# A change to a kernel

A Trainium2 kernel in raw Bass. Each change is traced through the code before it is run; then its result is given, and at the end why.

## The inputs

From the reference program:

~~~python
kernel_name = 'mk_flamingo_gated_d2_seqx_r8_c5c51d'
~~~

The reference program's inputs, by name, type and shape:

~~~text
x: float32 [128, 64, 128]
ctx_1024: float32 [128, 64, 128]
mask_1x1xSxS2_ik0: int32 [1, 1, 64, 64]
g_xattn: float32 [2]
g_ffn: float32 [2]
L0_xattn_Wq: float32 [128, 128]
L0_xattn_bq: float32 [128]
L0_xattn_Wk: float32 [128, 128]
L0_xattn_bk: float32 [128]
L0_xattn_Wv: float32 [128, 128]
L0_xattn_bv: float32 [128]
L0_xattn_Wo: float32 [128, 128]
L0_xattn_bo: float32 [128]
L0_ffn_gate_w: float32 [128, 4]
L0_ffn_gate_b: float32 [4]
L0_ffn_dp_w1: float32 [128, 64]
L0_ffn_dp_b1: float32 [64]
L0_ffn_dp_w2: float32 [64, 1]
L0_ffn_dp_b2: float32 [1]
L0_ffn_ew1: float32 [4, 128, 256]
L0_ffn_eb1: float32 [4, 256]
L0_ffn_ew2: float32 [4, 256, 128]
L0_ffn_eb2: float32 [4, 128]
L1_xattn_Wq: float32 [128, 128]
L1_xattn_bq: float32 [128]
L1_xattn_Wk: float32 [128, 128]
L1_xattn_bk: float32 [128]
L1_xattn_Wv: float32 [128, 128]
L1_xattn_bv: float32 [128]
L1_xattn_Wo: float32 [128, 128]
L1_xattn_bo: float32 [128]
L1_ffn_w1: float32 [512, 128]
L1_ffn_conv_w: float32 [512, 1, 3]
L1_ffn_conv_b: float32 [512]
L1_ffn_w2: float32 [128, 512]
~~~

## The kernel

This version passes the check below. Parts that the changes do not touch are left out, as marked.

~~~python
import math
import concourse.bass as bass
from concourse import mybir
from contextlib import ExitStack
F32 = mybir.dt.float32
BF16 = mybir.dt.bfloat16
F32R = mybir.dt.float32r
I32 = mybir.dt.int32
ALU = mybir.AluOpType
ACT = mybir.ActivationFunctionType
AX = mybir.AxisListType
P = 128
B, S, D = 128, 64, 128
H, HD = 16, 8
BT = P // S
T = B // BT
# ... lines 17 to 23 stand in the diff
G = 4
NG = T // G
GW = E + DPH
F = 512
FC = F // P
TAPS = 3
VW = HD + 1
LN_EPS = 1e-5
Q_EPS = 1e-5
SCALE = 1.0 / math.sqrt(HD)
NEG = 1e30
ROUND = 1.5 * 2.0 ** 23
C_ID, C_ONE, C_J, C_H, C_TIE, C_THR, C_POW, C_RND, C_EPS, C_NEG, C_ID2 = \
    0, 128, 256, 264, 266, 282, 285, 286, 287, 288, 289
C_ALL = 417
def build(nc, a, out):
    with ExitStack() as ctx:
        def sb(name, shape, dt=F32):
            return ctx.enter_context(nc.sbuf_tensor(name, shape, dt))
        def sem(name):
            return ctx.enter_context(nc.semaphore(name))
# ... lines 45 to 50 stand in the diff
        ones = const[:, C_ONE:C_ONE + P]
        ident16 = sb("ident16", [P, P], BF16)
        x_all = sb("x_all", [P, T * D])
        tg = sb("tg", [P, 4])
        graw = sb("graw", [P, 4])
        w_t = sb("w_t", [P, 2, 4, P])
        b_col = sb("b_col", [P, 2, 3])
        bo_row = sb("bo_row", [P, 2, P])
        w_v = w_t[:, :, 2, :].rearrange("p l (h w) -> p l h w", h=2)
        neg_mask = sb("neg_mask", [P, S], BF16)
# ... lines 61 to 98 left out
        vb = sb("vb", [P, 2, G * BT * NPAIR, 2, VW])
        smax = sb("smax", [P, H])
        prob = sb("prob", [P, 2, H * S])
        prob_t = sb("prob_t", [P, NPAIR, P])
        rden = sb("rden", [P, H])
        o_n = sb("o_n", [P, 2, P])
        o_t = sb("o_t", [P, P])
# ... lines 106 to 147 left out
        zeros = sb("zeros", [P, 2, BT])
        tap_hi = sb("tap_hi", [P, 2, S + 2, BT], F32R)
        tap_lo = sb("tap_lo", [P, 2, S + 2, BT], F32R)
# ... lines 151 to 157 left out
        names = """const_in w0_in w1_in b_in bo_in moe_w_in ffn_w_in g_in mask_in
# ... lines 159 to 163 left out
            p_tr p_copied pv_mm rden_done o_norm o_tr o_copied wo_mm bo_added x_attn
# ... lines 165 to 167 left out
            eb_mult eb_v eb_added y_mm y_v
# ... lines 169 to 175 left out
        def wait(eng, name, value):
            if isinstance(value, int) and value <= 0:
                return
            eng.wait_ge(s[name], value)
        def in_registers(eng, *values):
            for v in values:
                if not isinstance(v, int):
                    eng.compute_val(v)
        def lead_in(step, first, last, T=T, mod=2):
            for t in range(first, last + 1):
                step(t, t % mod, lambda k: 0 <= t + k < T)
        def run_tiles(eng, step, lead, lag, lo=2, T=T, first=None, before=(), body=2, mod=2):
            before = dict(before)
            n = (T - lead - lo) // body
            def straight(first, end):
                for t in range(first, end):
                    if t in before:
                        before[t]()
                    step(t, t % mod, lambda k: 0 <= t + k < T)
            straight(-lead if first is None else first, lo)
            if lo in before:
                before[lo]()
            with eng.Fori(0, n) as i:
                for k in range(body):
                    step(i * body + (lo + k), (lo + k) % mod, lambda k: True)
            straight(lo + body * n, T + lag)
        TILES8 = dict(body=8, mod=8, lo=8)
        def x_tile(t):
            return x_all[:, bass.ds(t * D, D)]
        def ln_stats(dve, t, par):
            wait(dve, "x_attn", T + t + 1)
            wait(dve, "ln_mv", t - 1)
            dve.bn_stats(ln_st[:, par, :], x_tile(t)).then_inc(s["ln"], 1)
# ... lines 209 to 214 left out
        def ln_rstd(pool, t, par):
# ... lines 216 to 220 left out
            step(ln_ve[:, par, :], ln_mv[:, par, 1:2], const[:, C_EPS:C_EPS + 1], ALU.add)
# ... lines 222 to 226 left out
        def ln_apply(act, t, par, free, free_at):
            wait(act, "ln_ready", LN_STEPS * (t + 1))
            wait(act, free, free_at)
            act.activation(xn[:, par, :], x_tile(t), ACT.Identity, bias=ln_nr[:, par, :],
# ... lines 231 to 242 left out
        def _(sp):
# ... lines 244 to 260 left out
            def later_weights():
                load(w_t[:, 1, :, :], a["w_attn"][1], "w1_in")
# ... lines 263 to 279 left out
            load(w_t[:, 0, :, :], a["w_attn"][0], "w0_in")
# ... lines 281 to 286 left out
            run_tiles(sp, attention0, 3, 0, T=NG, first=-1, before={2: later_weights})
            def attention1(u, par, has):
                if has(2):
                    load_ctx(1, u + 2, par)
            run_tiles(sp, attention1, 2, 0, T=NG)
            def store(t, par, has):
                wait(sp, "x_out", t + 1)
                sp.dma_start(out[bass.ds(t, 1)].rearrange("o p d -> p (o d)"), x_tile(t)).then_inc(stored, 16)
            run_tiles(sp, store, 0, 0)
            sp.wait_ge(stored, 16 * T)
        @block.gpsimd
        def _(pool):
            pool.memset(zeros[:], 0.0).then_inc(s["zero_set"], 1)
            pool.wait_ge(s["const_in"], 16)
            def group_rstd(n, gp):
# ... lines 302 to 306 left out
                stat(a_ve[:], a_mv[:, gp, :, 1], all_tiles(C_EPS), ALU.add)
# ... lines 308 to 313 left out
            def normalise_pair(n, t, j):
# ... lines 315 to 322 left out
                pool.tensor_tensor(a_xn[:, g, :], a_xn[:, g, :], per_tile(a_nr), ALU.add).then_inc(s["a_xn_ready"], G // 2)
            def expand_k(gp, h):
                pool.tensor_scalar(kj[:, gp, h, :], k_sb[:], const[:, C_J + h:C_J + h + 1], 0.0,
                                   ALU.mult, ALU.add).then_inc(s["kj_ready"], 1)
# ... lines 327 to 332 left out
            def attention(L):
                def step(t, k, has):
# ... lines 335 to 349 left out
                    if has(0):
                        wait(pool, "a_xn_ready", n + 1)
                        pool.tensor_tensor(x_tile(t), x_tile(t), bo_row[:, L, :], ALU.add)\
                            .then_inc(s["bo_added"], 1)
                return step
            def experts(u, par, has):
                def add_biases(k, j):
# ... lines 357 to 359 left out
                    pool.tensor_tensor(eb_acc[:, :, :], eb_t[:, j % 2, 0:2, :], eb_t[:, j % 2, 2:4, :], ALU.add)\
                        .then_inc(s["eb_v"], 1)
                    pool.wait_ge(s["eb_v"], 2 * t + 1)
                    pool.tensor_tensor(eb_sum[:], eb_acc[:, 0, :], eb_acc[:, 1, :], ALU.add)\
                        .then_inc(s["eb_v"], 1)
                    pool.wait_ge(s["eb_v"], 2 * t + 2)
                    pool.tensor_tensor(x_tile(t), x_tile(t), eb_sum[:], ALU.add).then_inc(s["eb_added"], 1)
# ... lines 367 to 369 left out
                if has(3):
# ... lines 371 to 377 left out
                    step(m_ve[:, 1 - par, :], m_mv[:, 1 - par, :, 1], all_tiles(C_EPS), ALU.add)
# ... lines 379 to 383 left out
                if has(0) and not has(1):
                    lead_in(attention1, -4, -1, mod=8)
# ... lines 386 to 388 left out
            def normalise_group(g, gp):
# ... lines 390 to 397 left out
                pool.tensor_tensor(m_xn[:], m_xn[:], per_tile(m_nr), ALU.add).then_inc(s["m_xn_ready"], G)
            def split_weights(half):
                pool.wait_ge(s["ew1_hi_done"], half + 1)
                c = slice(half * EC // 2, (half + 1) * EC // 2)
                e = slice(half * E // 2, (half + 1) * E // 2)
                pool.tensor_tensor(ew1_lo[:, c, :].rearrange("p c h -> p (c h)"), ew1[:, e, :].rearrange("p e h -> p (e h)"),
                                   ew1_hi[:, c, :].rearrange("p c h -> p (c h)"), ALU.subtract).then_inc(s["ew1_lo_done"], 1)
            attention1 = attention(1)
            def ternary(w, i):
                k = TERN_DVE + 3 * i
                pool.wait_ge(s["tern"], k)
                pool.tensor_scalar(w, w, f_s[:, 4 + i:5 + i], ROUND, ALU.mult, ALU.add).then_inc(s["tern"], 1)
                pool.wait_ge(s["tern"], k + 1)
                pool.tensor_scalar(w, w, -ROUND, 1.0, ALU.add, ALU.min).then_inc(s["tern"], 1)
                pool.wait_ge(s["tern"], k + 2)
                pool.tensor_scalar(w, w, -1.0, 0.0, ALU.max, ALU.add).then_inc(s["tern"], 1)
            def tap_scales():
                pool.wait_ge(s["tern"], 1)
                pool.tensor_scalar(f_cw[:], f_cw[:], f_s[:, 2:3], 0.0, ALU.mult, ALU.add).then_inc(s["cw_scaled"], 1)
# ... lines 417 to 428 left out
            run_tiles(pool, attention(0), 8, 0, first=0, before={
                T - 8: lambda: lead_in(experts, -3, -3, NG), T - 6: lambda: lead_in(experts, -2, -2, NG),
                T - 5: lambda: normalise_group(0, 0), T - 3: lambda: (normalise_group(1, 1), split_weights(0)),
                T - 2: lambda: split_weights(1)}, **TILES8)
            run_tiles(pool, experts, 3, 1, T=NG, first=-1, before={
                NG - 3: lambda: (lead_in(attention1, -8, -5, mod=8), ternary(f_w1[:], 0)),
                NG - 2: lambda: ternary(f_w2[:].rearrange("p c d -> p (c d)"), 1)})
            pool.wait_ge(s["setup_v"], 2)
            run_tiles(pool, attention1, 8, 0, first=0, before={
                1: tap_scales, 4: lambda: tap_weights(0), 6: lambda: tap_weights(1), 7: lambda: tap_weights(2)}, **TILES8)
            def ffn(t, par, has):
# ... lines 440 to 447 left out
                if has(-2):
# ... lines 449 to 452 left out
                    pool.tensor_scalar(q2[:, par, :], hact[:, par, :], sc_q[:, o, 1:2], ROUND, ALU.mult, ALU.add)\
                        .then_inc(s["q2_ready"], 1)
                if has(2):
# ... lines 456 to 458 left out
                    pool.tensor_scalar(xdq[:, par, :], q1[:], -ROUND, sc_i[:, o, 0:1], ALU.add, ALU.mult)\
# ... lines 460 to 462 left out
            run_tiles(pool, ffn, 4, 2, lo=4, first=-2, body=4)
        @block.scalar
        def _(act):
            act.wait_ge(s["zero_set"], 1)
            act.activation(tg[:], zeros[:].rearrange("p a b -> p (a b)"), ACT.Tanh).then_inc(s["tanh_done"], 1)
            def scale_wo(L):
                act.wait_ge(s["w0_in" if L == 0 else "w1_in"], 16)
                act.activation(w_t[:, L, 3, :], w_t[:, L, 3, :], ACT.Copy, scale=tg[:, L:L + 1])\
                    .then_inc(s["wo_scaled"], 1)
            def exponentials(n, p, half):
                wait(act, "sub_done", 2 * n + half + 1)
                v = prob[:, p, half * 512:(half + 1) * 512]
                act.activation(v, v, ACT.Exp, scale=SCALE).then_inc(s["exp_done"], 1)
            def copy_p(n, half):
# ... lines 477 to 488 stand in the diff
                act.activation(xn_t[:], src, ACT.Copy).then_inc(s["xn_copied"], G)
            def copy_k(L, src):
                act.activation(k_sb[:], src, ACT.Identity, bias=b_col[:, L, 1:2]).then_inc(s["k_ready"], G)
            def copy_q(L, gp, src):
                act.activation(q_sb[:, gp, :].rearrange("p (g b s) -> p g b s", g=G, b=BT),
                               src.rearrange("p (g s b) -> p g b s", g=G, b=BT),
                               ACT.Identity, bias=b_col[:, L, 0:1])\
                    .then_inc(s["q_ready"], G)
            def copy_v(gp, src):
                for h in range(2):
                    p = slice(h * S, (h + 1) * S)
                    act.activation(vb[p, gp, :, h, 0:HD], src[p].rearrange("p (g v) -> p g v", v=HD), ACT.Copy)\
                        .then_inc(s["v_ready"], G // 2)
            def attention(L, beside=()):
                beside = dict(beside)
# ... lines 504 to 519 stand in the diff
                        wait(act, "q_mm", f)
                        copy_xn(bank[FRONT])
                    if j == 0 and has(4):
                        f = n + 4
                        wait(act, "k_mm", f + G)
                        wait(act, "kj_ready", f)
                        copy_k(L, bank[FRONT])
                    if j == 1 and has(3):
                        f = n + 3
                        wait(act, "q_mm", f + G)
                        wait(act, "scores_mm", f - G)
                        copy_q(L, 1 - gpar, bank[FRONT])
                    if j == 2 and has(2):
# ... lines 533 to 535 left out
                        copy_v(1 - gpar, bank[FRONT])
                    if isinstance(t, int) and t in beside:
                        beside[t]()
                return step
            def bias_products(g, gp, j):
# ... lines 541 to 543 left out
                for e in range(E):
                    act.activation(eb_t[:, j % 2, e, :], eb2[:, e * P:(e + 1) * P], ACT.Copy,
# ... lines 546 to 554 left out
            def copy_mx(g, gp):
                wait(act, "mx_tr", g + 1)
                wait(act, "gate_mm", g)
                act.activation(mxt[:], bank[FRONT], ACT.Copy).then_inc(s["mx_copied"], 1)
                wait(act, "hid_mm", EC * (g - 1))
                act.activation(mx_hi[:, gp, :], bank[FRONT], ACT.Copy).then_inc(s["mx_hi_done"], 1)
            def normalise(g, gp):
                wait(act, "m_ready", 4 * (g + 1))
                wait(act, "mx_tr", g)
                for j in range(G):
                    act.activation(m_xn[:, j, :], x_tile(G * g + j), ACT.Identity,
                                   bias=m_nr[:, gp, j:j + 1], scale=m_rs[:, gp, j:j + 1])\
                        .then_inc(s["m_xn_ready"], 1)
            def experts(u, par, has):
# ... lines 569 to 582 left out
                if last:
                    lead_in(attention1, -5, -5, mod=8)
# ... lines 585 to 587 left out
                if last:
                    lead_in(attention1, -4, -4, mod=8)
# ... lines 590 to 592 left out
                if last:
                    lead_in(attention1, -3, -3, mod=8)
                if has(0):
                    bias_products(u, par, 1)
                if last:
                    lead_in(attention1, -2, -2, mod=8)
            def split_weights(half):
                act.wait_ge(s["moe_w_in"], 16 * MOE_LOADS)
                c = slice(half * EC // 2, (half + 1) * EC // 2)
                e = slice(half * E // 2, (half + 1) * E // 2)
                act.activation(ew1_hi[:, c, :].rearrange("p c h -> p (c h)"), ew1[:, e, :].rearrange("p e h -> p (e h)"),
# ... lines 604 to 616 stand in the diff
                copy_o(0, n)
                relu(0, 0, 5, bank[1])
                relu(0, 0, 6, bank[2])
                bias_products(0, 0, 0)
                bias_products(0, 0, 1)
            attention1 = attention(1, {T - 2: lambda: copy_xq(0, 0), T - 1: lambda: copy_xq(1, 1)})
            def first_groups():
                act.wait_ge(s["a_ready"], 4)
                for j in range(G):
                    act.activation(a_xn[:, j, :], x_tile(j), ACT.Identity, bias=a_nr[:, j:j + 1], scale=a_rs[:, j:j + 1])\
                        .then_inc(s["a_xn_ready"], 1)
                act.wait_ge(s["b_in"], 16)
                act.wait_ge(s["k_mm"], G)
                copy_k(0, bank[FRONT])
# ... lines 631 to 637 stand in the diff
                act.wait_ge(s["tanh_done"], 2)
                scale_wo(0)
                act.wait_ge(s["v_mm"], G)
                act.wait_ge(s["vb_set"], 3)
                copy_v(0, bank[OV])
                act.wait_ge(s["xn_tr"], 2 * G)
                copy_xn(bank[FRONT])
            first_groups()
            run_tiles(act, attention(0, {
                T - 5: lambda: copy_mx(0, 0), T - 2: lambda: relu(0, 0, 0, bank[FRONT])}), 5, 0, first=0, before={
                T - 4: lambda: split_weights(0), T - 3: lambda: split_weights(1)}, **TILES8)
            attention0_tail()
            scale_wo(1)
            run_tiles(act, experts, 2, 1, T=NG, first=1)
            lead_in(attention1, -1, -1, mod=8)
# ... lines 653 to 661 left out
            def copy_xq(t, par):
                wait(act, "xq_tr", t + 1)
                act.activation(x_t[:, par, :], bank[FRONT][:, 0:P], ACT.Copy)
                act.activation(shifted(tap_hi, par, 1), bank[FRONT][:, 0:P], ACT.Copy).then_inc(s["xhi_copied"], 1)
            def late_scale(t, par):
                wait(act, "sc_v", t + 5)
                wait(act, "x_out", t - 1)
                act.activation(sc_l[:, par:par + 1], sc_i[:, 1 - par, 1:2], ACT.Copy, scale=f_s[:, 6:7])\
                    .then_inc(s["sc_late"], 1)
            def ffn(t, par, has):
# ... lines 672 to 675 left out
                if has(-4):
                    wait(act, "q2_tr", t - 3)
                    wait(act, "out_mm", t - 5)
                    act.activation(q2t[:, par, :], bank[PT], ACT.Copy).then_inc(s["q2_copied"], 1)
# ... lines 680 to 685 left out
            def clear_edges():
                act.wait_ge(s["zero_set"], 1)
                for tap in (tap_hi, tap_lo):
                    for par in range(2):
                        act.activation(tap[:, par, 0:S + 2:S + 1, :], zeros[:], ACT.Copy).then_inc(s["edges_set"], 1)
            def copy_tap(k):
                act.wait_ge(s["tap_ready"], k + 1)
                act.activation(f_wk_hi[:, k, :], f_tap[:, k, :], ACT.Copy).then_inc(s["tap_copied"], 1)
            def copy_w2():
                act.wait_ge(s["tern"], TERN_DVE + 6)
                act.activation(f_w2t[:], f_w2[:], ACT.Copy).then_inc(s["w2t_copied"], 1)
            def normalise_tile(t):
# ... lines 698 to 709 stand in the diff
                silu(0, 0)
                copy_o(1, n)
                quantise(3, 1)
                normalise_tile(5)
                copy_xq(3, 1)
            run_tiles(act, attention1, 5, 0, first=0, before={
                T - 8: lambda: copy_tap(0), T - 7: lambda: copy_tap(1), T - 5: lambda: (copy_tap(2), normalise_tile(0)),
                T - 4: lambda: (clear_edges(), normalise_tile(1)), T - 3: lambda: (quantise(0, 0), normalise_tile(2)),
                T - 2: lambda: (quantise(1, 1), normalise_tile(3)), T - 1: copy_w2}, **TILES8)
            attention1_tail()
            run_tiles(act, ffn, 5, 5, lo=6, first=2, body=4)
        @block.vector
        def _(dve):
            def first_stats(u):
                dve.wait_ge(x_in[u], 16)
                for j in range(G):
                    dve.bn_stats(m_st[:, u, j, :], x_tile(G * u + j)).then_inc(s["a_ln"], 1)
# ... lines 727 to 739 left out
                    .then_inc(s["kj_ready"], 1)
            for par in range(2):
                dve.tensor_copy(vb[:, par, :, :, HD],
                                const[:, C_H:C_H + 2].unsqueeze(1).to_broadcast([P, G * BT * NPAIR, 2]))\
                    .then_inc(s["vb_set"], 1)
            def scale_bo(L):
                dve.tensor_scalar(bo_row[:, L, :], bo_row[:, L, :], tg[:, L:L + 1], None, ALU.mult)\
                    .then_inc(s["setup_v"], 1)
            def masks():
                dve.wait_ge(s["mask_in"], 16)
# ... lines 750 to 765 stand in the diff
                    .then_inc(s["o_norm"], 1)
            def attention(L):
# ... lines 768 to 775 stand in the diff
                        elif j == 0:
                            dve.wait_ge(x_in[1 - gpar], group_loads(t + 12, 1 - gpar))
                        wait(dve, "a_mean", n + 12)
                        if j == 0:
                            wait(dve, "a_ready", n + 12 - G)
                        dve.bn_stats(a_st[:, par, :], x_tile(t + 12)).then_inc(s["a_ln"], 1)
                        wait(dve, "a_ln", n + 13)
                    if has(0):
                        wait(dve, "scores_mm", n + 1)
                        wait(dve, "sub_done", 2 * n)
                        dve.tensor_reduce(smax[:].rearrange("p (r h) -> p r h", r=RH), sc, AX.X, ALU.max).then_inc(s["smax_done"], 1)
                    if has(12):
                        dve.bn_aggr(a_mv[:, 1 - gpar, j, :], a_st[:, par, :]).then_inc(s["a_mean"], 1)
                    if has(0):
                        wait(dve, "smax_done", n + 1)
                        wait(dve, "p_tr", 2 * (n - 1))
                        for half in range(2):
                            g = slice(2 * half, 2 * half + 2)
                            m = smax[:, half * 8:half * 8 + 8].rearrange("p (r h) -> p r h", r=2)
                            dve.tensor_tensor(
                                prob[:, par, half * 512:(half + 1) * 512].rearrange("p (r h k) -> p r h k", r=2, k=S),
                                sc[:, g], m.unsqueeze(3).to_broadcast([P, 2, JH, S]), ALU.subtract)\
# ... lines 798 to 803 stand in the diff
            def after(u, k):
                dve.wait_ge(s["gate_v"], GATE_STEPS * u + k)
            def per_tile(v, n):
                return v[:].unsqueeze(2).to_broadcast([P, G, n])
            lg = gl[:, :, 0:E]
            def gate_logits(u):
                wait(dve, "gate_mm", u + 1)
                wait(dve, "gate_done", u)
                gate(dve.tensor_tensor(gl[:], bank[FRONT][:, 0:G * GW].rearrange("p (g w) -> p g w", g=G),
                                       gate_b[:].unsqueeze(1).to_broadcast([P, G, GW]), ALU.add))
# ... lines 814 to 826 left out
            def gate_ties(u):
# ... lines 828 to 831 left out
                gate(dve.tensor_reduce(gz[:], gj[:], AX.X, ALU.add))
                after(u, 7)
                gate(dve.tensor_tensor(g_gt[:], g_gt[:], g_eq[:], ALU.add))
# ... lines 835 to 837 left out
            def gate_counts(u):
                after(u, 9)
                gate(dve.tensor_reduce(g_rank[:], g_gt[:], AX.X, ALU.add))
                after(u, 10)
                gate(dve.tensor_reduce(gk[:], gs3[:], AX.X, ALU.add))
# ... lines 843 to 849 left out
            def gate_sum(u):
                after(u, 14)
                gate(dve.tensor_reduce(g_sum[:], g_ew[:], AX.X, ALU.add))
# ... lines 853 to 855 left out
            def gate_weights(u, par):
                after(u, 16)
                wait(dve, "y_v", E * G * (u - 1))
# ... lines 859 to 862 left out
            def relu(u, par, c):
# ... lines 864 to 866 left out
                dve.tensor_scalar(hid[par][:, c, :], bank[c % 4], eb1[:, c:c + 1], 0.0, ALU.add, ALU.max)\
                    .then_inc(s["relu_v"], 1)
            def combine(g, gp, j, e):
                t = G * g + j
                src = x_tile(t) if e == 0 else y_acc[:, (e - 1) % 2, :]
                dst = x_tile(t) if e == E - 1 else y_acc[:, e % 2, :]
# ... lines 873 to 875 left out
                wait(dve, "y_v", E * t + e)
                dve.scalar_tensor_tensor(out=dst, in0=bank[6 + j % 2][:, e * P:(e + 1) * P],
                                         scalar=gwt[:, gp, j, e:e + 1], in1=src, op0=ALU.mult, op1=ALU.add)\
                    .then_inc(s["y_v"], 1)
# ... lines 880 to 882 left out
            def split_mx(g, gp):
                wait(dve, "mx_hi_done", g + 1)
                wait(dve, "hid_mm", EC * (g - 1))
                dve.tensor_tensor(mx_lo[:, gp, :], bank[FRONT], mx_hi[:, gp, :], ALU.subtract)\
                    .then_inc(s["mx_lo_done"], 1)
            def group_stats(g, gp):
                for j in range(G):
                    wait(dve, "x_attn", G * g + j + 1)
                    if j == 0:
                        wait(dve, "m_mean", G * (g - 1))
                    dve.bn_stats(m_st[:, gp, j, :], x_tile(G * g + j)).then_inc(s["m_ln"], 1)
# ... lines 894 to 949 left out
                ins.then_inc(s["tern"], 1)
            def weight_sum(i, w):
                dve.wait_ge(s["ffn_w_in"], 64)
                dve.tensor_reduce(f_s[:, i:i + 1], w, AX.X, ALU.add, apply_absolute_value=True).then_inc(s["ffn_sum"], 1)
            def weight_scales():
                dve.wait_ge(s["sum_mm"], 1)
                tern(dve.tensor_scalar(f_s[:, 2:4], bank[FRONT][:, G * GW:G * GW + 2], 1.0 / (F * D), Q_EPS,
                                       ALU.mult, ALU.max))
            def means(g):
                group_means_ready(g)
# ... lines 960 to 974 stand in the diff
                gate_weigh(0)
                gate_sum(0)
# ... lines 977 to 983 stand in the diff
                dve.wait_ge(s["tern"], 1)
                tern(dve.reciprocal(f_s[:, 4:6], f_s[:, 2:4]))
                tern(dve.tensor_scalar(f_s[:, 6:7], f_s[:, 3:4], tg[:, 3:4], None, ALU.mult))
                dve.wait_ge(s["tern"], TERN_DVE)
                dve.tensor_scalar(sc_f[:], ones[:, 0:2], 1.0 / 127.0, None, ALU.mult).then_inc(s["sc_set"], 1)
                dve.tensor_scalar(sc_m[:], ones[:, 0:2], 1.0, None, ALU.mult).then_inc(s["sc_set"], 1)
            def first_bias():
                dve.wait_ge(s["bo_in"], 16)
                dve.wait_ge(s["tanh_done"], 2)
                scale_bo(0)
            attention1 = attention(1)
            run_tiles(dve, attention(0), 12, 0, first=-4, before={
# ... lines 996 to 1002 left out
                T - 2: lambda: (gate_logits(0), weight_scales()), T - 1: lambda: gate_compare(0)}, **TILES8)
            attention0_tail()
            run_tiles(dve, experts, 3, 0, T=NG, first=1, before={
                NG - 4: lambda: (ffn_scales(), lead_in(attention1, -12, -9, mod=8)),
                NG - 3: lambda: lead_in(attention1, -8, -5, mod=8),
                NG - 1: lambda: lead_in(attention1, -4, -1, mod=8)})
# ... lines 1009 to 1011 left out
            lead_in(attention1, 0, 0, mod=8)
            combine_tile(*last, 2)
            combine_tile(*last, 3)
            def ffn(t, par, has):
# ... lines 1016 to 1022 left out
                if has(-5):
                    wait(dve, "out_mm", t - 4)
                    wait(dve, "sc_late", t - 4)
                    dve.scalar_tensor_tensor(out=x_tile(t - 5), in0=bank[6][:, 0:P], scalar=sc_l[:, o:o + 1],
                                             in1=x_tile(t - 5), op0=ALU.mult, op1=ALU.add).then_inc(s["x_out"], 1)
# ... lines 1028 to 1044 left out
                if has(0):
                    wait(dve, "conv_mm", t + 1)
                    wait(dve, "silu_done", t - 1)
                    dve.tensor_tensor(hpre[:, par, :], bank[par], f_cb[:], ALU.add).then_inc(s["hpre_done"], 1)
                if scales:
# ... lines 1050 to 1052 left out
                        wait(dve, "x_max", t + 4)
                    if has(1):
                        wait(dve, "xq_ready", t + 2)
                    if has(-3):
                        wait(dve, "sc_late", t - 2)
                    dve.scalar_tensor_tensor(out=sc_i[:, par, :], in0=sc_m[:], scalar=Q_EPS, in1=sc_f[:],
                                             op0=ALU.max, op1=ALU.mult).then_inc(s["sc_v"], 1)
                    dve.wait_ge(s["sc_v"], t + 4)
                    if not has(-1) and has(1):
                        wait(dve, "q1_done", t + 2)
# ... lines 1063 to 1076 stand in the diff
                T - 4: lambda: lead_in(ffn, -3, -3), T - 3: lambda: lead_in(ffn, -2, -2),
                T - 2: lambda: lead_in(ffn, -1, -1)}, **TILES8)
            attention1_tail()
            run_tiles(dve, ffn, 5, 5, lo=6, first=2, body=4)
        @block.tensor
        def _(pe):
            def tr(dst, src):
                return pe.transpose(dst, src, ident)
# ... lines 1085 to 1100 stand in the diff
                    for b in range(BT):
                        q = slice(b * S, (b + 1) * S)
                        last = pe.matmul(bank[OV][q, i * 2 * VW:(i + 1) * 2 * VW], prob_t[:, i, q],
                                         vb[:, k // G, v0 + b * NPAIR + i, :, :].rearrange("p h v -> p (h v)"),
                                         start=True, stop=True, skip_group_check=True)
# ... lines 1106 to 1116 stand in the diff
            def project_q(L, dst):
                pe.matmul(dst, w_t[:, L, 0, :], xn_t[:], start=True, stop=True).then_inc(s["q_mm"], G)
            def project_v(L, gp, dst):
                for i in range(G * BT):
                    for h in range(2):
                        last = pe.matmul(dst[h * S:(h + 1) * S, i * S:(i + 1) * S],
                                         ctx_t[:, gp, i * S:(i + 1) * S], w_v[:, L, h, :],
                                         start=True, stop=True, skip_group_check=True)
                last.then_inc(s["v_mm"], G)
            def attention(L, beside=()):
                beside = dict(beside)
                def step(t, k, has):
                    n = L * T + t
                    j, gpar, par = k % G, k // G, k % 2
                    if has(0):
# ... lines 1132 to 1140 left out
                                pe.matmul(bank[r][:, 0:SW].rearrange("p (h k) -> p h k", k=S), ident16[c, :],
                                          neg_mask[c, :].unsqueeze(1).to_broadcast([64, JH, S]),
                                          start=True, stop=False, skip_group_check=True)
                        for b in range(BT):
                            q = slice(b * S, (b + 1) * S)
                            g = slice(j * P + b * S, j * P + (b + 1) * S)
                            for r in range(RH):
                                c = slice(r * 32, r * 32 + 32)
                                last = pe.matmul(bank[r][q, 0:SW], q_sb[c, gpar, g], kj[c, gpar, :, g],
                                                 start=(L == 0), stop=True, skip_group_check=True)
# ... lines 1151 to 1160 stand in the diff
                        pe.wait_ge(ctx_ld[1 - gpar], group_loads(n + 4, 1 - gpar))
                        wait(pe, "xn_copied", n + 4 + G)
                        project_k(L, 1 - gpar, bank[FRONT])
                    if j == 1 and has(3):
                        wait(pe, "k_ready", n + 3 + G)
                        project_q(L, bank[FRONT])
                    if j == 2 and has(2):
                        wait(pe, "q_ready", n + 2 + G)
                        project_v(L, 1 - gpar, bank[FRONT])
                    if j == 3 and has(5):
                        f = n + 5
                        wait(pe, "a_xn_ready", f + G)
                        wait(pe, "v_ready", f)
# ... lines 1174 to 1183 stand in the diff
                    pe.matmul(bank[OV][:, 0:P], ident, ident, start=True, stop=True)
            def first_group_front():
                keep_busy(6)
                pe.wait_ge(s["w0_in"], 16)
                pe.wait_ge(ctx_ld[0], 16)
                project_k(0, 0, bank[FRONT])
                for j in range(G):
                    pe.wait_ge(s["a_xn_ready"], j + 1)
# ... lines 1192 to 1198 stand in the diff
                pe.wait_ge(s["k_ready"], G)
                for j in range(G):
                    last = tr(bank[FRONT][:, j * P:(j + 1) * P], a_xn[:, j, :])
                last.then_inc(s["xn_tr"], G)
            def y_tile(g, gpar, j):
                if j == 0:
                    wait(pe, "relu_a", len(RELU_A) * (g + 1))
                    wait(pe, "relu_v", len(RELU_V) * (g + 1))
                wait(pe, "y_v", E * (G * g + j - 1))
                for e in range(E):
# ... lines 1209 to 1223 left out
            def gate_mm(u):
                for j in range(G):
                    last = pe.matmul(bank[FRONT][:, j * GW:(j + 1) * GW], mxt[:, j * P:(j + 1) * P], gate_w[:],
                                     start=True, stop=True)
                last.then_inc(s["gate_mm"], 1)
            def transpose_mx(g):
                wait(pe, "m_xn_ready", G * (g + 1))
                wait(pe, "gate_v", GATE_STEPS * (g - 1) + 1)
                for j in range(G):
                    last = tr(bank[FRONT][:, j * P:(j + 1) * P], m_xn[:, j, :])
# ... lines 1234 to 1238 left out
            def experts(u, par, has):
# ... lines 1240 to 1253 left out
                else:
                    wait(pe, "gate_v", GATE_STEPS * u + 1)
                    lead_in(attention1, -5, -5, mod=8)
# ... lines 1257 to 1261 left out
                if not has(1):
                    lead_in(attention1, -4, -4, mod=8)
# ... lines 1264 to 1268 left out
                if not has(1):
                    lead_in(attention1, -3, -3, mod=8)
                if has(-1):
                    y_tile(u - 1, o, 3)
            def first_gate():
                mx_ready(0)
                pe.wait_ge(s["ffn_sum"], 2)
                pe.matmul(bank[FRONT][:, G * GW:G * GW + 2], ones, f_s[:, 0:2], start=True, stop=True)\
# ... lines 1277 to 1281 left out
            def first_hidden():
                pe.wait_ge(s["gate_v"], 1)
                pe.wait_ge(s["tern"], 1)
                pe.wait_ge(s["ew1_lo_done"], 1)
                hidden(0, 0, 0, bank[FRONT])
            def second_group():
                pe.wait_ge(s["relu_a"], 1)
                transpose_mx(1)
            def attention0_tail():
                n = T - 1
# ... lines 1292 to 1310 stand in the diff
            attention1 = attention(1, {T - 2: lambda: first_xq(), T - 1: lambda: second_xq()})
            first_group_front()
            run_tiles(pe, attention(0, {
                0: beside_first_scores,
                T - 5: first_group, T - 3: first_gate, T - 2: first_hidden, T - 1: second_group}), 5, 0, first=0, **TILES8)
            attention0_tail()
            pe.wait_ge(s["x_attn"], T)
            pe.wait_ge(s["wo_scaled"], 2)
            pe.wait_ge(s["w1_in"], 16)
            run_tiles(pe, experts, 1, 0, T=NG, first=1)
            last = (NG - 1, (NG - 1) % 2)
            lead_in(attention1, -2, -2, mod=8)
            y_tile(*last, 0)
            y_tile(*last, 1)
            lead_in(attention1, -1, -1, mod=8)
            pe.wait_ge(s["mask_v"], 2)
            lead_in(attention1, 0, 0, mod=8)
# ... lines 1328 to 1336 left out
            def transpose_xq(t, par):
                wait(pe, "xq_ready", t + 1)
                tr(bank[FRONT][:, 0:P], xdq[:, par, :]).then_inc(s["xq_tr"], 1)
            def ffn(t, par, has):
# ... lines 1341 to 1355 left out
                if has(-3):
                    wait(pe, "q2_int", t - 2)
                    wait(pe, "q2_copied", t - 3)
                    for c in range(FC):
                        last = pe.matmul(bank[PT][:, c * P:(c + 1) * P], q2b[:, o, c * P:(c + 1) * P], eye16[:],
# ... lines 1361 to 1364 left out
                transpose_xq(0, 0)
            def second_xq():
                pe.wait_ge(s["xhi_copied"], 1)
                transpose_xq(1, 1)
            def attention1_tail():
                n = 2 * T - 1
                pe.wait_ge(s["sub_done"], 4 * T)
                pe.wait_ge(s["tap_copied"], TAPS)
                pe.wait_ge(s["tap_split"], TAPS)
                pe.wait_ge(s["edges_set"], 4)
# ... lines 1375 to 1398 stand in the diff
            run_tiles(pe, ffn, 5, 4, lo=6, first=2, body=4)
def constants(np):
    c = np.zeros((P, C_ALL), np.float32)
    p = np.arange(P)
    c[:, C_ID:C_ID + P] = np.eye(P)
    c[:, C_ONE:C_ONE + P] = 1
    for j in range(JH):
        c[:, C_J + j] = (p // HD) % JH == j
    c[:, C_ID2:C_ID2 + P] = p[:, None] % S == p[None, :] % S
    for h in range(2):
# ... lines 1409 to 1422 left out
def layouts(np, v):
# ... lines 1424 to 1427 left out
    return {
        "x": v["x"].reshape(NG, G, BT, S, D).transpose(0, 3, 2, 1, 4).reshape(NG, P, G * D),
        "ctx": v["ctx_1024"].reshape(NG, G * P, D).transpose(0, 2, 1),
        "mask": np.concatenate([v["mask_1x1xSxS2_ik0"][0, 0]] * BT, 0),
# ... lines 1432 to 1441 left out
def kernel(**inputs):
# ... lines 1443 to 1459 left out
    return np.ascontiguousarray(y.reshape(T, S, BT, D).transpose(0, 2, 1, 3).reshape(B, S, D))
~~~

## The check

Each version is built for the chip and then run in the instruction-level simulator with its race detector on. The run must end, and the outputs must be finite and agree with the reference within bounds. A version can fail by a data race, a semaphore race, a deadlock, NaN or inf, wrong values, a read of memory that it has not written, or a refusal by the build. The simulator fills memory that was never written with NaN and refuses most reads of bytes that still belong to an earlier tile. The race detector takes semaphore waits and drains, with what follows from them, as order. Queue order serves between TensorE's matmuls and transposes, except in the row-tile case below; on another engine it does not order a compute instruction's write after an earlier compute instruction's read, whatever the distance. It also counts as data races, when nothing orders them, two engines on one PSUM bank and 32-partition quadrant, reads included; two matmuls from different row tiles of one tiling mode into one bank and quadrant; and two Pool instructions in which different Q7 cores both read or both write the same 16 partitions, the cores being counted from each operand's start partition. A wait on an engine's compute instruction covers its earlier compute instructions. Most reads of SBUF or PSUM bytes last written under another tensor's name are refused, padding included.

## Change 1, to the kernel above

~~~diff
--- before.py
+++ after.py
@@ -17,7 +17,7 @@
 NPAIR = H // 2
 JH, RH = 4, 4
 SW = JH * S
-PT, FRONT, OV, OW = 4, 5, 6, 7
+PT, FRONT, OV, PT2 = 4, 5, 6, 7
 E, HE = 4, 256
 EC = E * HE // P
 DPH = 64
@@ -45,6 +45,7 @@
         score = ctx.enter_context(nc.psum_tensor("score", [P, RH * 512], F32))
         bank = [score[:, i * 512:(i + 1) * 512] for i in range(RH)] + \
             [ctx.enter_context(nc.psum_tensor(f"bank{i}", [P, 512], F32))[:] for i in range(RH, 8)]
+        o_tr_ps, wo_ps = bank[OV][:, 2 * P:3 * P], bank[OV][:, 3 * P:4 * P]
         sc = score[:].rearrange("p (r w) -> p r w", r=RH)[:, :, 0:SW].rearrange("p r (h k) -> p r h k", k=S)
         const = sb("const", [P, C_ALL])
         ident = const[:, C_ID:C_ID + P]
@@ -477,12 +478,12 @@
                 wait(act, "pv_mm", n)
                 wait(act, "p_tr", 2 * n + half + 1)
                 act.activation(prob_t[:, 4 * half:4 * half + 4, :].rearrange("p i q -> p (i q)"),
-                               bank[PT], ACT.Copy).then_inc(s["p_copied"], 1)
+                               bank[(PT, PT2)[half]], ACT.Copy).then_inc(s["p_copied"], 1)
             def copy_o(L, n):
                 wait(act, "o_tr", n + 1)
                 wait(act, "wo_mm", n)
                 act.activation(o_t[:].rearrange("p (s b) -> p b s", b=BT),
-                               bank[OW][:, 0:P].rearrange("p (b s) -> p b s", b=BT),
+                               o_tr_ps.rearrange("p (b s) -> p b s", b=BT),
                                ACT.Identity, bias=b_col[:, L, 2:3])\
                     .then_inc(s["o_copied"], 1)
             def copy_xn(src):
@@ -504,16 +505,14 @@
                 def step(t, k, has):
                     n = L * T + t
                     j, gpar, par = k % G, k // G, k % 2
-                    o = 1 - par
-                    if has(-1):
-                        exponentials(n - 1, o, 1)
-                        copy_p(n - 1, 0)
                     if has(-3):
                         copy_o(L, n - 3)
+                    if has(-1):
+                        copy_p(n - 1, 0)
+                        copy_p(n - 1, 1)
                     if has(0):
                         exponentials(n, par, 0)
-                    if has(-1):
-                        copy_p(n - 1, 1)
+                        exponentials(n, par, 1)
                     if j == 3 and has(5):
                         f = n + 5
                         wait(act, "xn_tr", f + G)
@@ -604,13 +603,12 @@
                                ACT.Copy).then_inc(s["ew1_hi_done"], 1)
             def attention0_tail():
                 n = T - 1
-                exponentials(n, n % 2, 1)
                 copy_mx(1, 1)
                 exp_gate(0)
+                copy_o(0, n - 2)
                 copy_p(n, 0)
-                copy_o(0, n - 2)
+                copy_p(n, 1)
                 relu(0, 0, 2, bank[2])
-                copy_p(n, 1)
                 normalise(2, 0)
                 copy_o(0, n - 1)
                 relu(0, 0, 4, bank[0])
@@ -631,7 +629,7 @@
                 act.wait_ge(s["xn_tr"], G)
                 copy_xn(bank[PT])
                 act.wait_ge(s["q_mm"], G)
-                copy_q(0, 0, bank[OW])
+                copy_q(0, 0, bank[PT2])
                 act.wait_ge(s["g_in"], 32)
                 act.wait_ge(s["tanh_done"], 1)
                 act.activation(tg[:], graw[:], ACT.Tanh).then_inc(s["tanh_done"], 1)
@@ -698,12 +696,11 @@
                 ln_apply(act, t, t % 2, "q1_done", t - 1)
             def attention1_tail():
                 n = 2 * T - 1
-                exponentials(n, n % 2, 1)
                 act.activation(gz[:], zeros[:].rearrange("p a b -> p (a b)"), ACT.Silu)
+                copy_o(1, n - 2)
                 copy_p(n, 0)
-                copy_o(1, n - 2)
+                copy_p(n, 1)
                 quantise(2, 0)
-                copy_p(n, 1)
                 normalise_tile(4)
                 copy_o(1, n - 1)
                 copy_xq(2, 0)
@@ -750,16 +747,17 @@
                 dve.tensor_scalar(m_keep[:], m_int[:], 0.0, None, ALU.not_equal).then_inc(s["mask_v"], 1)
                 dve.wait_ge(s["mask_v"], 1)
                 dve.tensor_scalar(neg_mask[:], m_keep[:], 1.0, NEG, ALU.subtract, ALU.mult).then_inc(s["mask_v"], 1)
-            def residual(n, t):
+            def residual(n, t, o_tr=None):
                 wait(dve, "wo_mm", n + 1)
+                wait(dve, "o_tr", n + 2 if o_tr is None else o_tr)
                 wait(dve, "bo_added", n + 1)
-                dve.tensor_tensor(x_tile(t), bank[OW][:, P:2 * P], x_tile(t), ALU.add).then_inc(s["x_attn"], 1)
+                dve.tensor_tensor(x_tile(t), wo_ps, x_tile(t), ALU.add).then_inc(s["x_attn"], 1)
             def divide(n, k):
                 ov = bank[OV][:, 0:H * VW].rearrange("p (h v) -> p h v", h=H)
                 wait(dve, "pv_mm", n + 1)
+                wait(dve, "o_tr", n)
                 wait(dve, "o_norm", n)
                 dve.reciprocal(rden[:], ov[:, :, HD]).then_inc(s["rden_done"], 1)
-                wait(dve, "o_tr", n - 1)
                 wait(dve, "rden_done", n + 1)
                 dve.tensor_tensor(o_n[:, k % 2, :].rearrange("p (h v) -> p h v", h=H), ov[:, :, 0:HD],
                                   rden[:].unsqueeze(2).to_broadcast([P, H, HD]), ALU.mult)\
@@ -768,8 +766,6 @@
                 def step(t, k, has):
                     n = L * T + t
                     j, gpar, par = k % G, k // G, k % 2
-                    if has(-4):
-                        residual(n - 4, t - 4)
                     if has(12):
                         if L == 1:
                             wait(dve, "y_v", E * (t + 13))
@@ -798,6 +794,8 @@
                                 .then_inc(s["sub_done"], 1)
                     if has(-2):
                         divide(n - 2, k)
+                    if has(-4):
+                        residual(n - 4, t - 4)
                 return step
             def gate(ins):
                 ins.then_inc(s["gate_v"], 1)
@@ -960,15 +958,15 @@
                 group_means(g, g % 2)
             def attention0_tail():
                 n = T - 1
-                residual(n - 3, n - 3)
                 relu(0, 0, 1)
                 divide(n - 1, n - 1)
+                residual(n - 3, n - 3)
                 dve.wait_ge(s["thr_done"], 1)
                 gate_ties(0)
-                residual(n - 2, n - 2)
                 split_mx(1, 1)
                 relu(0, 0, 3)
                 divide(n, n)
+                residual(n - 2, n - 2)
                 gate_counts(0)
                 gate_select(0)
                 residual(n - 1, n - 1)
@@ -977,7 +975,7 @@
                 gate_reciprocal(0)
                 gate_weights(0, 0)
                 group_stats(3, 1)
-                residual(n, n)
+                residual(n, n, n + 1)
                 relu(0, 0, 7)
                 means(3)
             def ffn_scales():
@@ -1063,14 +1061,14 @@
                     dve.reciprocal(sc_q[:, par, :], sc_i[:, par, :]).then_inc(s["sc_ready"], 1)
             def attention1_tail():
                 n, t = 2 * T - 1, T - 1
+                divide(n - 1, n - 1)
                 residual(n - 3, t - 3)
-                divide(n - 1, n - 1)
-                residual(n - 2, t - 2)
                 lead_in(ffn, 0, 0)
                 divide(n, n)
+                residual(n - 2, t - 2)
                 residual(n - 1, t - 1)
                 lead_in(ffn, 1, 1)
-                residual(n, t)
+                residual(n, t, n + 1)
             dve.wait_ge(s["sc_set"], 2)
             run_tiles(dve, attention1, 12, 0, first=1, before={
                 T - 7: lambda: lead_in(ffn, -5, -5), T - 6: lambda: lead_in(ffn, -4, -4),
@@ -1085,16 +1083,18 @@
             pe.wait_ge(s["const_in"], 16)
             def transpose_p(n, k, half):
                 wait(pe, "exp_done", 2 * n + half + 1)
-                wait(pe, "p_copied", 2 * n + half)
+                wait(pe, "p_copied", 2 * n + half - 1)
                 for i in range(4):
                     c = (half * 4 + i) * P
-                    last = tr(bank[PT][:, i * P:(i + 1) * P], prob[:, k % 2, c:c + P])
+                    last = tr(bank[(PT, PT2)[half]][:, i * P:(i + 1) * P], prob[:, k % 2, c:c + P])
                 last.then_inc(s["p_tr"], 1)
             def values(n, k):
                 v0 = k % G * BT * NPAIR
                 if k % G == 0:
                     wait(pe, "v_ready", n + G)
                 wait(pe, "o_norm", n)
+                wait(pe, "x_attn", n - 2)
+                wait(pe, "o_copied", n - 1)
                 for i in range(NPAIR):
                     if i % 4 == 0:
                         wait(pe, "p_copied", 2 * n + i // 4 + 1)
@@ -1106,11 +1106,11 @@
                 last.then_inc(s["pv_mm"], 1)
             def transpose_o(n, k):
                 wait(pe, "o_norm", n + 1)
-                wait(pe, "x_attn", n)
-                tr(bank[OW][:, 0:P], o_n[:, k % 2, :]).then_inc(s["o_tr"], 1)
+                tr(o_tr_ps, o_n[:, k % 2, :]).then_inc(s["o_tr"], 1)
             def project_o(L, n):
                 wait(pe, "o_copied", n + 1)
-                pe.matmul(bank[OW][:, P:2 * P], o_t[:], w_t[:, L, 3, :], start=True, stop=True)\
+                wait(pe, "x_attn", n)
+                pe.matmul(wo_ps, o_t[:], w_t[:, L, 3, :], start=True, stop=True)\
                     .then_inc(s["wo_mm"], 1)
             def project_k(L, gp, dst):
                 pe.matmul(dst, w_t[:, L, 1, :], ctx_t[:, gp, :], start=True, stop=True).then_inc(s["k_mm"], G)
@@ -1151,10 +1151,15 @@
                         last.then_inc(s["scores_mm"], 1)
                     if has(-2):
                         values(n - 2, (k - 2) % 8)
-                    if has(-1):
-                        transpose_p(n - 1, (k - 1) % 8, 0)
+                    if has(-4):
+                        project_o(L, n - 4)
                     if has(-3):
                         transpose_o(n - 3, (k - 3) % 8)
+                    if has(-1):
+                        if L == 1 and isinstance(t, int) and t == 1:
+                            pe.wait_ge(s["y_v"], E * T)
+                        transpose_p(n - 1, (k - 1) % 8, 0)
+                        transpose_p(n - 1, (k - 1) % 8, 1)
                     if isinstance(t, int) and t in beside:
                         beside[t]()
                     if j == 0 and has(4):
@@ -1174,10 +1179,6 @@
                         for i in range(G):
                             last = tr(bank[FRONT][:, i * P:(i + 1) * P], a_xn[:, i, :])
                         last.then_inc(s["xn_tr"], G)
-                    if has(-1):
-                        transpose_p(n - 1, (k - 1) % 8, 1)
-                    if has(-3):
-                        project_o(L, n - 3)
                 return step
             def keep_busy(n):
                 for _ in range(n):
@@ -1192,7 +1193,7 @@
                     last = tr(bank[PT][:, j * P:(j + 1) * P], a_xn[:, j, :])
                 last.then_inc(s["xn_tr"], G)
                 pe.wait_ge(s["xn_copied"], G)
-                project_q(0, bank[OW])
+                project_q(0, bank[PT2])
                 project_v(0, 0, bank[OV])
             def beside_first_scores():
                 pe.wait_ge(s["a_xn_ready"], 2 * G)
@@ -1292,19 +1293,21 @@
                 pe.wait_ge(s["sub_done"], 2 * T)
                 hidden(0, 0, 1, bank[1])
                 values(n - 1, (n - 1) % 8)
+                project_o(0, n - 3)
+                transpose_o(n - 2, n - 2)
                 transpose_p(n, n % 8, 0)
-                transpose_o(n - 2, n - 2)
+                transpose_p(n, n % 8, 1)
                 hidden(0, 0, 2, bank[2])
-                transpose_p(n, n % 8, 1)
-                project_o(0, n - 2)
                 hidden(0, 0, 3, bank[3])
                 values(n, n % 8)
+                project_o(0, n - 2)
                 transpose_o(n - 1, n - 1)
                 pe.wait_ge(s["ew1_lo_done"], 2)
                 hidden(0, 0, 4, bank[0])
+                wait(pe, "o_norm", n + 1)
                 project_o(0, n - 1)
+                transpose_o(n, n)
                 hidden(0, 0, 5, bank[1])
-                transpose_o(n, n)
                 hidden(0, 0, 6, bank[2])
                 project_o(0, n)
                 hidden(0, 0, 7, bank[3])
@@ -1375,24 +1378,26 @@
                 pe.wait_ge(s["xlo_done"], 1)
                 conv_tap(0, 0)
                 values(n - 1, (n - 1) % 8)
+                project_o(1, n - 3)
+                transpose_o(n - 2, n - 2)
                 transpose_p(n, n % 8, 0)
-                transpose_o(n - 2, n - 2)
+                transpose_p(n, n % 8, 1)
                 conv_tap(0, 1)
-                transpose_p(n, n % 8, 1)
-                project_o(1, n - 2)
                 conv_tap(0, 2)
                 values(n, n % 8)
+                project_o(1, n - 2)
                 transpose_o(n - 1, n - 1)
                 transpose_xq(2, 0)
                 pe.wait_ge(s["xlo_done"], 2)
                 conv_tap(1, 0)
+                wait(pe, "o_norm", n + 1)
                 project_o(1, n - 1)
+                transpose_o(n, n)
                 conv_tap(1, 1)
-                transpose_o(n, n)
                 conv_tap(1, 2)
                 project_o(1, n)
                 transpose_xq(3, 1)
-            run_tiles(pe, attention1, 5, 0, first=1, before={2: lambda: pe.wait_ge(s["y_v"], E * T)}, **TILES8)
+            run_tiles(pe, attention1, 5, 0, first=1, **TILES8)
             attention1_tail()
             pe.wait_ge(s["w2t_copied"], 1)
             pe.wait_ge(s["ident16_done"], 2)
~~~

### Trace

1. The hunks, in order.
- Constants: `OW` becomes `PT2`, still bank 7.
- `o_tr_ps` and `wo_ps` are new views: bank 6 (`OV`), columns 256:384 and 384:512.
- ACT `copy_p`: half 0 reads bank 4, half 1 reads bank 7. `copy_o` reads `o_tr_ps`.
- ACT attention step: now `copy_o(n-3)`, `copy_p(n-1, 0)`, `copy_p(n-1, 1)`, then both exponentials of n.
- ACT `attention0_tail`, `first_groups`, `attention1_tail`: reordered, and `copy_q` reads bank 7.
- DVE `residual`: reads `wo_ps`, with a new wait `o_tr` n+2 (or n+1 for the last).
- DVE `divide`: the `o_tr` wait moves up and becomes n.
- DVE step and tails: `residual` follows `divide`.
- PE `transpose_p`: two banks, `p_copied` wait loosened by one.
- PE `values`: new waits on `x_attn` n-2 and `o_copied` n-1.
- PE `transpose_o` loses its `x_attn` wait and `project_o` gains it.
- PE step and both tails: reordered. The `y_v` wait moves to t == 1.

2. Probability banks. `transpose_p(n, k, half)` waits `p_copied` >= 2n + half - 1. For n=5, half 0 needs 9, which is after `copy_p(4, 0)`, the ninth increment, and that is the last reader of bank 4. Half 1 needs 10, after `copy_p(4, 1)`, the last reader of bank 7. ACT waits `p_tr` 2n+half+1 before reading. The loosened count matches two banks. `prob_t` has a reader in `values(4)`, and `copy_p(5, ...)` waits `pv_mm` >= 5. This closes.

3. Column ranges in bank 6. `values` writes columns up to NPAIR * 2 * VW = 8 * 18 = 144. The new views start at 256, so bytes do not overlap. The whole 2 KiB bank is shared, though, so every cross-engine pair on it needs order. Every attention matmul there is a single `start=True, stop=True`, so the Trainium skill's PSUM page on cleared written-bits costs nothing: no accumulation is open.

4. PE order on bank 6 in step n=5 of layer 0: `values(3)`, `project_o(1)`, `transpose_o(2)`. The earlier step 4 ended with `transpose_o(1)`, after `project_o(0)`.
- `values(3)` waits `o_norm` 3 (`divide(2)` done), `x_attn` 1 (`residual(0)` done), `o_copied` 2 (`copy_o(1)` done). All readers of step 4 are finished.
- `project_o(1)` waits `o_copied` 2 and `x_attn` 1, already met.
- `transpose_o(2)` waits `o_norm` 3, already met.
So PE writes never meet an old reader. This direction closes.

5. New readers against these PE writes.
- `divide(3)` waits `pv_mm` 4 and `o_tr` 3, and `transpose_o(2)` is the third `o_tr` and the last PE write to bank 6 in the step.
- `residual(1)` waits `wo_mm` 2 and `o_tr` 3.
- `copy_o(2)` waits `o_tr` 3 and `wo_mm` 2.
The next PE write, `values(4)`, waits `o_norm` 4, `x_attn` 2 and `o_copied` 3, hence all three readers. PE against reader is closed in both directions.

6. Readers against each other. Question: what orders ACT's `copy_o(2)` with DVE's `divide(3)` and `residual(1)`? All three read bank 6 on all 128 partitions. All three are released by the same event, `transpose_o(2)` raising `o_tr` to 3.
- DVE's printed waits before `divide(3)` in step 5: `scores_mm` 6, `sub_done` 10, `smax_done` 6, `p_tr` 8, `pv_mm` 4, `o_tr` 3, `o_norm` 3. `p_tr` 8 comes from PE step 4. None names `o_copied`.
- Indirectly: PE's `project_o(1)` and `values(3)` wait only for `o_copied` 2, that is `copy_o(1)`. `copy_o(2)` makes the third increment, first awaited by `values(4)` in PE step 6. DVE step 5 needs nothing from PE step 6.
- The other way: ACT before `copy_o(2)` has issued `exponentials(4, ..)`, needing `sub_done` 10 from DVE step 4. Its own waits are `o_tr` 3 and `wo_mm` 2. PE's path to `transpose_o(2)` needs `divide(2)` only. Nothing on ACT waits for `o_norm` 4 or `x_attn` 2.
- `bo_added` comes from Pool and is waited after `divide`, so it cannot order `divide(3)`.
The pair is unordered both ways.

7. First occurrence. In step 3, PE runs `transpose_o(0)`. ACT's `copy_o(0)` waits `o_tr` 1 (its `wo_mm` wait is 0). DVE's `divide(1)` waits `pv_mm` 2 and `o_tr` 1. Both are then free to read bank 6 at once. Before the change `divide` read bank 6 and `copy_o` bank 7, and on bank 7 `residual` alternated with `copy_o` through `o_copied` and `x_attn`. The merge into one bank loses that separation. The Trainium skill's PSUM page gives ScalarE-read with VectorE-read on one bank and quadrant as a collision even on disjoint columns, and the check counts reads.

8. Deadlock. PE step n waits for `copy_p(n-2)`, `copy_o(n-4)`, `divide(n-3)`, `residual(n-5)` and `exponentials(n-1, 1)`, each in step n-1 of its engine. Those need `transpose_o(n-4)`, `project_o(n-5)` and `transpose_p(n-2, ..)`, all PE step n-1. No cycle.

9. Tail of layer 0, n = 15 if T is 64/... is not needed: symbolically, `project_o(0, n-1)` waits `x_attn` n-1 from `residual(n-2)`, which needs `o_tr` n from `transpose_o(n-1)`, issued earlier. `residual(n-1)` needs `o_tr` n+1 from `transpose_o(n)`, issued right after `project_o(n-1)`. `project_o(n)` then waits `x_attn` n. This progresses. The final `residual(n, n, n+1)` uses the last existing `o_tr` count. The tails keep the same unordered read pair, `copy_o(n-1)` with `divide(n)`.

10. Correction to step 9: T is B // BT = 128 // 2 = 64, so n is 63 there. The argument does not change.

11. Layer change. The moved `y_v` wait sits at t == 1, ahead of the first layer 1 `transpose_p`, which writes bank 7 that `combine` reads. `run_tiles` gives t=1 as an int since `first=1` and `lo=8`. `values` starts at t=2, later in PE order. This closes.

12. Weighing. Shapes are legal, PE ordering is sound, and no cycle appears. The fault is ACT's `copy_o(m-1)` and DVE's `divide(m)` (also `residual(m-2)`) reading bank 6 with no order, from tile 0 on every schedule. The forecast is a data race by PSUM bank conflict.

Verdict before the run: it fails with a data race (chance of passing: 4 in 100).

### Result

The version failed with a data race.

~~~text
PsumBankConflict: PSUM bank conflict (core 0): DVE READ(bank6) and the earlier Activation READ(bank6) both use PSUM bank 6, partitions 0-31, and nothing orders them: the earlier instruction is Activation instruction #28 and engine DVE is only synchronized with Activation instructions through #23.
Prior Instruction I-1761 : ACT Activation wait:S[o_tr]>=1 out=[dt.float32@o_t_set:[[128, 128], [1, 2], [2, 64]]] in=[dt.float32@bank6_set+256:[[512, 128], [1, 128]], dt.float32@b_col_set+2:[[6, 128], [1, 1]], 1, 0] func=ActivationFunctionType.Identity  update:S[o_copied]++1
Current Instruction I-3582 : DVE Reciprocal wait:S[o_norm]>=1 out=[dt.float32@rden_set:[[16, 128], [1, 16]]] in=[dt.float32@bank6_set+8:[[512, 128], [9, 16]]]  update:S[rden_done]++1
~~~

## Trying a fix

Steps 6 and 7 found this: bank 6 is read by `copy_o(0)` (`bank6_set+256`, `o_copied`) and by the `reciprocal` of `divide(1)` (`bank6_set+8`, `rden_done`). DVE's `o_tr` waits, in `residual` too, must become `o_copied` waits. `copy_o(0, n - 2)` moves before `exp_gate(0)`.

~~~diff
--- before.py
+++ after.py
@@ -605,6 +605,6 @@
                 n = T - 1
                 copy_mx(1, 1)
+                copy_o(0, n - 2)
                 exp_gate(0)
-                copy_o(0, n - 2)
                 copy_p(n, 0)
                 copy_p(n, 1)
@@ -750,5 +750,5 @@
             def residual(n, t, o_tr=None):
                 wait(dve, "wo_mm", n + 1)
-                wait(dve, "o_tr", n + 2 if o_tr is None else o_tr)
+                wait(dve, "o_copied", n + 2 if o_tr is None else o_tr)
                 wait(dve, "bo_added", n + 1)
                 dve.tensor_tensor(x_tile(t), wo_ps, x_tile(t), ALU.add).then_inc(s["x_attn"], 1)
@@ -756,5 +756,5 @@
                 ov = bank[OV][:, 0:H * VW].rearrange("p (h v) -> p h v", h=H)
                 wait(dve, "pv_mm", n + 1)
-                wait(dve, "o_tr", n)
+                wait(dve, "o_copied", n)
                 wait(dve, "o_norm", n)
                 dve.reciprocal(rden[:], ov[:, :, HD]).then_inc(s["rden_done"], 1)
~~~

`divide(m)` and `residual(m-2)` now follow `copy_o(m-1)`, whose own `o_tr` wait keeps the PE order. `copy_o(m)` already follows both through `o_norm` and `x_attn`. The counts exist, including n + 1 in the tails. The new risk is a deadlock where ACT work ahead of a copy needs later DVE work; the moved copy avoids it at `exp_gate(0)`. The left-out waits behind `normalise(2, 0)` and a hidden bank conflict elsewhere remain possible. Chance of passing: 80 in 100.

The patched version passed the check.

The run confirms that the patched version passes in the simulator; it was not run on a chip. The two `o_copied` waits cure the fault and keep the bank change, but DVE now waits out each ACT copy. "the moved copy avoids it" is unproven: the waits of `exp_gate` are left out, so that hunk rests on a guess. No other printed place needs mending.

## Why change 1 failed

The deciding rule is stated by the check and by the Trainium skill's PSUM page: two engines on one bank and quadrant conflict, reads included. Before the change the copy read bank 7, so the old `divide` wait was enough. A chip could be harmed too, where the two reads overlap in time: that page measured ScalarE-read against VectorE-read as raising `PSUM_COLLISION`, with mostly wrong data in the readers.

The trace in hindsight. The trace's forecast was right, and step 6 decided it. Step 6 is false in two places. One is a list: "DVE's printed waits before `divide(3)` in step 5" omits `a_mean` 17 and `a_ln` 18; DVE raises both, so neither wait orders `copy_o`. The other is "PE's path to `transpose_o(2)` needs `divide(2)` only": `values(3)` and `project_o(1)` before it also wait for `x_attn` 1, from `residual(0)`, as step 4 says. That is still DVE step 4, so `divide(3)` stays unordered with the copy. Step 1 is false in a detail: `first_groups` is not reordered, and its hunk only renames bank 7, which `copy_q` read before the change too. Step 9's "n = 15" is false; T is 64 and n is 63, as step 10 puts right. The claim that nothing on ACT waits for `o_norm` 4 or `x_attn` 2 leans partly on left-out lines; the message settles that DVE did not know of the copy. The message does not name the other pair, `residual(m-2)` with `copy_o(m-1)`; the patched version orders it, and the tail pair as well.

To carry over. When a change moves a matmul or transpose output into a PSUM bank that another engine already reads, check every pair of readers on different engines that touch the same 32-partition quadrant for an order between them, not only writer against reader. Two readers released by the same semaphore are not ordered with each other by that alone.
